# A change to a kernel

A Trainium2 kernel in raw Bass. Each change is traced through the code before it is run; then its result is given, and at the end why.

## The inputs

From the reference program:

~~~python
kernel_name = 'mk_conv_seq_d2_conv_nchw512_6e242d'
~~~

The reference program's inputs, by name, type and shape:

~~~text
x: float32 [2, 512, 48, 48]
L0_conv_gn_w: float32 [512]
L0_conv_gn_b: float32 [512]
L0_conv_qkv_w: float32 [1536, 512]
L0_conv_qkv_b: float32 [1536]
L0_conv_proj_w: float32 [512, 512]
L0_conv_proj_b: float32 [512]
L1_conv_Wq: float32 [576, 512]
L1_conv_Wk: float32 [576, 512]
L1_conv_Wv: float32 [512, 512]
L1_conv_Wout: float32 [512, 512]
L1_conv_bout: float32 [512]
~~~

## The kernel

This version passes the check below. Parts that the changes do not touch are left out, as marked.

~~~python
from contextlib import ExitStack
import concourse.bass as bass
from concourse import mybir
F32 = mybir.dt.float32
F32R = mybir.dt.float32r
ALU = mybir.AluOpType
ACT = mybir.ActivationFunctionType
AX = mybir.AxisListType
P = 128
B, C, HW = 2, 512, 48 * 48
T = B * HW
CT = C // P
D = 64
PAIRS = C // (2 * D)
GROUP = C // 32
CH = 384
NCH = T // CH
TT = CH // P
KT = HW // P
JB = HW // CH
KC = KT // 3
SLOTS = 2 * KC
NB = B * PAIRS * JB
SCALE = float(D) ** -0.5
GN_EPS = 1e-5
SHIFT_DVE = 208
EXP_LAG = 8
PV_LAG = SLOTS + 5
PV_COUNTS = [2, 2, 2, 2, 1, 2, 1, 1, 2, 1, 1, 1]
PV_TILES = [list(range(sum(PV_COUNTS[:v]), sum(PV_COUNTS[:v + 1]))) for v in range(SLOTS)]
DEN_AT = SLOTS - KT // 2
LAST_USE = [max(max(v for v in range(SLOTS) if set(PV_TILES[v]) & {3 * c, 3 * c + 1, 3 * c + 2}),
                DEN_AT + (3 * c + 2) // 2) for c in range(KC)]
INVERT_AT = [0, 1, 2, 4, 5, 6]
PARTS = len(INVERT_AT)
def is_block(t, *numbers):
    return isinstance(t, int) and t in numbers
def sb_(ctx, nc, name, shape, dt=F32):
    return ctx.enter_context(nc.sbuf_tensor(name, shape, dt))
def group_norm_stage(nc, x_sb, par, gmat, x_d):
    with ExitStack() as ctx:
# ... lines 42 to 48 left out
        aa = sb_(ctx, nc, "gn_scale", [P, B * CT])
        bb = sb_(ctx, nc, "gn_shift", [P, B * CT])
        pm = ctx.enter_context(nc.psum_tensor("gn_mean", [P, 512], F32))
        pv = ctx.enter_context(nc.psum_tensor("gn_pvar", [P, 512], F32))
        x_in = [ctx.enter_context(nc.semaphore(f"x_in{n}")) for n in range(B * CT)]
        stats = ctx.enter_context(nc.semaphore("stats"))
        mean_mm = ctx.enter_context(nc.semaphore("mean_mm"))
        var_mm = ctx.enter_context(nc.semaphore("var_mm"))
        dev_done = ctx.enter_context(nc.semaphore("dev_done"))
        var_done = ctx.enter_context(nc.semaphore("var_done"))
        root_done = ctx.enter_context(nc.semaphore("root_done"))
        step = ctx.enter_context(nc.semaphore("gn_step"))
        block = ctx.enter_context(nc.Block())
        N = B * CT
        @block.sync
        def _(sp):
            for n in range(N):
                b, c = divmod(n, CT)
                sp.dma_start(x_sb[:, c, b * HW:(b + 1) * HW],
                             x_d[c * P:(c + 1) * P, b * HW:(b + 1) * HW]).then_inc(x_in[n], 16)
        @block.tensor
        def _(pe):
            pe.wait_ge(stats, N)
            nc.tensor.matmul(pm[:, 0:N], gmat[:, :], mv[:, :, 0], start=True, stop=True).then_inc(mean_mm, 1)
            pe.wait_ge(dev_done, 1)
            nc.tensor.matmul(pv[:, 0:N], gmat[:, :], vv[:, :], start=True, stop=True).then_inc(var_mm, 1)
        @block.scalar
        def _(act):
            act.wait_ge(var_done, 1)
            nc.scalar.activation(sd[:, :], vv[:, :], ACT.Sqrt).then_inc(root_done, 1)
        @block.vector
        def _(dve):
            done = [0]
            def then(ins):
                done[0] += 1
                ins.then_inc(step, 1)
                return done[0]
            for n in range(N):
# ... lines 87 to 110 left out
            k = then(nc.vector.tensor_scalar(tmp[:, :], tmp[:, :], -0.5, 1.5, ALU.mult, ALU.add))
            dve.wait_ge(step, k)
            k = then(nc.vector.tensor_tensor(rs[:, :], rs[:, :], tmp[:, :], ALU.mult))
            dve.wait_ge(step, k)
            for b in range(B):
                s = slice(b * CT, (b + 1) * CT)
                k = then(nc.vector.tensor_tensor(aa[:, s], rs[:, s], par["gn_w"], ALU.mult))
            dve.wait_ge(step, k)
            k = then(nc.vector.tensor_tensor(tmp[:, :], aa[:, :], pm[:, 0:N], ALU.mult))
            dve.wait_ge(step, k)
            for b in range(B):
                s = slice(b * CT, (b + 1) * CT)
                k = then(nc.vector.tensor_tensor(bb[:, s], par["gn_b"], tmp[:, s], ALU.subtract))
            dve.wait_ge(step, k)
            for n in range(N):
                b, c = divmod(n, CT)
                xs = x_sb[:, c, b * HW:(b + 1) * HW]
                nc.vector.tensor_scalar(xs, xs, aa[:, n:n + 1], bb[:, n:n + 1], ALU.mult, ALU.add)
def load_stage(nc, loads):
    with ExitStack() as ctx:
        loaded = ctx.enter_context(nc.semaphore("const_loaded"))
        block = ctx.enter_context(nc.Block())
        @block.sync
        def _(sp):
            for dst, src in loads:
                sp.dma_start(dst, src).then_inc(loaded, 16)
            sp.wait_ge(loaded, 16 * len(loads))
def chunk_stage(nc, name, psum, bufs, src=None, out_proj=None, qkv=None):
    with ExitStack() as ctx:
        def sem(n):
            return ctx.enter_context(nc.semaphore(f"{name}_{n}"))
        xc, att, res, hl, vo = bufs["xc"], bufs["att"], bufs["res"], bufs["hl"], bufs["vo"]
        att_in = [sem(f"att_in{p}") for p in range(2)]
        res_in = [sem(f"res_in{p}") for p in range(2)]
        xc_ready = sem("xc_ready")
        out_mm = sem("out_mm")
        qk_mm = sem("qk_mm")
        v_mm = sem("v_mm")
        high_done = sem("high_done")
        low_done = sem("low_done")
        v_done = sem("v_done")
        q_stored, k_stored = sem("q_stored"), sem("k_stored")
        v_stored = [sem(f"v_stored{p}") for p in range(2)]
        x_stored = [sem(f"x_stored{p}") for p in range(2)]
        block = ctx.enter_context(nc.Block())
        MT = 2 * CT
        XR = CT if out_proj else 1
        def qk_bank(m):
            return psum[:, m % 4, 0:CH]
        def v_bank(p, tt):
            return psum[:, 4 + (TT * p + tt) % 2, 0:C]
        def out_bank(m):
            return psum[:, 6 + m % 2, 0:CH]
        @block.sync
        def _(sp):
            with sp.Fori(0, NCH // 2) as it:
                for p in range(2):
                    i = 2 * it + p
                    tok = bass.ds(i * CH, CH)
                    if out_proj:
                        sp.wait_ge(out_mm, CT * (2 * it))
                        sp.dma_start(att[p][:, :, :], out_proj["att"].rearrange("(c p) t -> p c t", p=P)[:, :, tok])\
                            .then_inc(att_in[p], 16)
                        sp.wait_ge(xc_ready, XR * (2 * it))
                        sp.dma_start(res[p][:, :, :], out_proj["res"].rearrange("(c p) t -> p c t", p=P)[:, :, tok])\
                            .then_inc(res_in[p], 16)
                for p in range(2):
                    i = 2 * it + p
                    tok = bass.ds(i * CH, CH)
                    if out_proj:
                        sp.wait_ge(xc_ready, XR * (i + 1))
                        sp.dma_start(out_proj["dst"].rearrange("(c p) t -> p c t", p=P)[:, :, tok], xc[p][:, :, :])\
                            .then_inc(x_stored[p], 16)
                    if qkv:
                        for half, stored in ((0, q_stored), (1, k_stored)):
                            sp.wait_ge(low_done, MT * i + CT * (half + 1))
                            sp.dma_start(
                                qkv["qk"].rearrange("m w p t -> p (m w) t")[:, half * MT:(half + 1) * MT, tok],
                                hl[half].rearrange("p m w t -> p (m w) t")).then_inc(stored, 16)
                        sp.wait_ge(v_done, TT * (i + 1))
                        sp.dma_start(qkv["v"][bass.ds(i * CH, CH), :].rearrange("(a p) d -> p a d", p=P),
                                     vo[p][:, :, :]).then_inc(v_stored[p], 16)
            for p in range(2):
                if out_proj:
                    sp.wait_ge(x_stored[p], 16 * (NCH // 2))
                if qkv:
                    sp.wait_ge(v_stored[p], 16 * (NCH // 2))
            if qkv:
                sp.wait_ge(q_stored, 16 * NCH)
                sp.wait_ge(k_stored, 16 * NCH)
        @block.tensor
        def _(pe):
            with pe.Fori(0, NCH // 2) as it:
                for p in range(2):
                    i = 2 * it + p
                    if out_proj:
                        pe.wait_ge(att_in[p], 16 * (it + 1))
                        for m in range(CT):
                            if m >= 2:
                                pe.wait_ge(xc_ready, XR * i + m - 1)
                            for c in range(CT):
                                mm = nc.tensor.matmul(out_bank(m), out_proj["w"][:, c, m * P:(m + 1) * P],
                                                      att[p][:, c, :], start=(c == 0), stop=(c == CT - 1))
                            mm.then_inc(out_mm, 1)
                    pe.wait_ge(xc_ready, XR * (i + 1))
                    if not qkv:
                        continue
                    for m in range(MT):
                        if m >= 4:
                            pe.wait_ge(low_done, MT * i + m - 3)
                        elif m == 0:
                            pe.wait_ge(low_done, MT * i)
                        for c in range(CT):
                            mm = nc.tensor.matmul(qk_bank(m), qkv["w"][:, c, m * P:(m + 1) * P], xc[p][:, c, :],
                                                  start=(c == 0), stop=(c == CT - 1 and not qkv["emb"]))
                        if qkv["emb"]:
                            e = qkv["emb"]
                            mm = nc.tensor.matmul(qk_bank(m), e["w"][:, m * P:(m + 1) * P],
                                                  e["x"][:, bass.ds(i * CH, CH)], start=False, stop=True)
                        mm.then_inc(qk_mm, 1)
                    for tt in range(TT):
                        if tt >= 2:
                            pe.wait_ge(v_done, TT * i + tt - 1)
                        elif tt == 0:
                            pe.wait_ge(v_done, TT * i)
                        for c in range(CT):
                            mm = nc.tensor.matmul(v_bank(p, tt), xc[p][:, c, tt * P:(tt + 1) * P], qkv["wv"][:, c, :],
                                                  start=(c == 0), stop=(c == CT - 1))
                        mm.then_inc(v_mm, 1)
        @block.scalar
        def _(act):
            if not qkv:
                return
            with act.Fori(0, NCH // 2) as it:
                for p in range(2):
                    i = 2 * it + p
                    for m in range(MT):
                        half, mm = divmod(m, CT)
                        if mm == 0:
                            act.wait_ge((q_stored, k_stored)[half], 16 * i)
                        act.wait_ge(qk_mm, MT * i + m + 1)
                        high = hl[half][:, mm, 0, :].bitcast(F32R)
                        if qkv["bias"] is not None:
                            a = nc.scalar.activation(high, qk_bank(m), ACT.Identity, bias=qkv["bias"][:, m:m + 1])
                        else:
                            a = nc.scalar.activation(high, qk_bank(m), ACT.Copy)
                        a.then_inc(high_done, 1)
        @block.vector
        def _(dve):
            with dve.Fori(0, NCH // 2) as it:
                for p in range(2):
                    i = 2 * it + p
                    if out_proj:
                        dve.wait_ge(res_in[p], 16 * (it + 1))
                        dve.wait_ge(x_stored[p], 16 * it)
                        if qkv:
                            dve.wait_ge(v_mm, TT * (2 * it))
                        for m in range(CT):
                            dve.wait_ge(out_mm, CT * i + m + 1)
                            nc.vector.scalar_tensor_tensor(
                                out=xc[p][:, m, :], in0=out_bank(m), scalar=out_proj["bias"][:, m:m + 1],
                                in1=res[p][:, m, :], op0=ALU.add, op1=ALU.add).then_inc(xc_ready, 1)
                    else:
                        dve.wait_ge(v_mm, TT * (2 * it))
                        nc.vector.tensor_copy(xc[p][:, :, :], src[:, :, bass.ds(i * CH, CH)]).then_inc(xc_ready, 1)
                    if not qkv:
                        continue
                    for m in range(MT):
                        half, mm = divmod(m, CT)
                        dve.wait_ge(high_done, MT * i + m + 1)
                        high, low = hl[half][:, mm, 0, :], hl[half][:, mm, 1, :].bitcast(F32R)
                        if qkv["bias"] is not None:
                            d = nc.vector.scalar_tensor_tensor(out=low, in0=qk_bank(m), scalar=qkv["bias"][:, m:m + 1],
                                                               in1=high, op0=ALU.add, op1=ALU.subtract)
                        else:
                            d = nc.vector.tensor_tensor(low, qk_bank(m), high, ALU.subtract)
                        d.then_inc(low_done, 1)
                    for tt in range(TT):
                        if tt == 0:
                            dve.wait_ge(v_stored[p], 16 * it)
                        dve.wait_ge(v_mm, TT * i + tt + 1)
                        if qkv["bv"] is not None:
                            d = nc.vector.tensor_tensor(vo[p][:, tt, :], v_bank(p, tt), qkv["bv"][:, :], ALU.add)
                        else:
                            d = nc.vector.tensor_copy(vo[p][:, tt, :], v_bank(p, tt))
                        d.then_inc(v_done, 1)
def attention_stage(nc, name, psum, bufs, qk_d, v_d, att_d):
    with ExitStack() as ctx:
        def sem(n):
            return ctx.enter_context(nc.semaphore(f"{name}_{n}"))
# ... lines 301 to 321 left out
        stored = [sem(f"stored{p}") for p in range(2)]
        block = ctx.enter_context(nc.Block())
        def scored_count(g):
            return SLOTS + g + 1
# ... lines 326 to 489 left out
        def _(pool):
            pool.sem_inc(pool_shifted, SLOTS)
            with pool.Fori(0, NB // 2) as it:
                for par in range(2):
                    t = 2 * it + par
                    for e in range(2):
                        u = 2 * t + e
                        pool.wait_ge(folded, 2 * (u + 1))
                        pool.wait_ge(dve_shifted, shifted_count(KC * (u - 1) - 1))
                        pool.wait_ge(pool_shifted, shifted_count(KC * (u - 1) - 1))
                        pool.sem_inc(reducing, 1)
                        nc.gpsimd.partition_all_reduce(mx[e][:, :], fold[e][:, :], P, bass.bass_isa.ReduceOp.max)\
                            .then_inc(mx_ready, 1)
                        for c in range(KC):
                            pool.wait_ge(mx_ready, u + 1)
                            pool.wait_ge(copied, SLOTS * t + KC * e + c + 1)
                            shift_part(nc.gpsimd, chunk_of(par, KC * e + c), e, SHIFT_DVE, CH)\
                                .then_inc(pool_shifted, 1)
# ... lines 508 to 568 left out
def first_scores(pe, nc, psum, kst, qst, q_in, k_in, s, scored):
# ... lines 570 to 572 left out
    for k in range(3):
        for w in range(2):
            mm = nc.tensor.matmul(psum[:, 3 * s + k, 0:CH], kst[:, 0, (3 * s + k) * P:(3 * s + k + 1) * P],
                                  qst[0][:, 2 * w, :], start=(w == 0), stop=(w == 1))
    mm.then_inc(scored, 1)
def program(nc, x, params, qkv_w, qkv_bv, proj_w, w1, w1v, w1e, wout, emb, consts, out):
    def dram(name, shape, dt=F32):
        return nc.dram_tensor(name, shape, dt, kind="Internal").ap()
    qk_d = dram("qk_scratch", (2 * CT, 2, P, T))
    v_d = dram("v_scratch", (T, C))
    att_d = dram("att_scratch", (C, T))
    h_d = dram("h_scratch", (C, T))
    with ExitStack() as ctx:
        const_sb = sb_(ctx, nc, "const_sb", [P, 32 + P + P])
        par_sb = sb_(ctx, nc, "par_sb", [P, 2 * CT + 2 * CT + CT + CT])
        ones, sel, gmat = const_sb[:, 0:32], const_sb[:, 32:32 + P], const_sb[:, 32 + P:32 + 2 * P]
        load_stage(nc, [(const_sb[:, :], consts), (par_sb[:, :], params)])
        par = {"gn_w": par_sb[:, 0:CT], "gn_b": par_sb[:, CT:2 * CT], "qkv_b": par_sb[:, 2 * CT:4 * CT],
               "proj_b": par_sb[:, 4 * CT:5 * CT], "bout": par_sb[:, 5 * CT:6 * CT]}
        def weights(w):
            return w.rearrange("(c p) n -> p c n", p=P)
        def chunk_bufs(c2, stage, out_proj, qkv):
            def two(name, shape):
                return [sb_(c2, nc, f"{name}{i}_{stage}", shape) for i in range(2)]
            return {"xc": two("xc", [P, CT, CH]),
                    "att": two("attc", [P, CT, CH]) if out_proj else None,
                    "res": two("resc", [P, CT, CH]) if out_proj else None,
                    "hl": two("hl", [P, CT, 2, CH]) if qkv else None,
                    "vo": two("vo", [P, TT, C]) if qkv else None}
        def attention(layer):
            with ExitStack() as c2:
                psum = c2.enter_context(nc.psum_tensor(f"psum_att{layer}", [P, 8, 512], F32))
                def two(name, shape, dt=F32):
                    return [sb_(c2, nc, f"{name}{i}_{layer}", shape, dt) for i in range(2)]
                bufs = {"kst": sb_(c2, nc, f"kst_{layer}", [P, 2, HW], F32R), "qst": two("qst", [P, 4, CH], F32R),
                        "vst": sb_(c2, nc, f"vst_{layer}", [P, KT, P]), "prob": two("prob", [P, 2, KT, CH]),
                        "run": two("run", [P, 3, CH]), "fold": two("fold", [P, CH]), "mx": two("mx", [P, CH]),
                        "den": sb_(c2, nc, f"den_{layer}", [P, CH]), "dsp": sb_(c2, nc, f"dsp_{layer}", [P, CH]), "pvr": sb_(c2, nc, f"pvr_{layer}", [P, CH]),
                        "rec": sb_(c2, nc, f"rec_{layer}", [P, CH]), "ob": two("ob", [P, CH]),
                        "ones": ones, "sel": sel}
                attention_stage(nc, f"att{layer}", psum, bufs, qk_d, v_d, att_d)
        with ExitStack() as c1:
            x_sb = sb_(c1, nc, "x_sb", [P, CT, T])
            wq = sb_(c1, nc, "wq0", [P, CT, 3 * C])
            bv = sb_(c1, nc, "bv0", [P, C])
            load_stage(nc, [(wq[:, :, :], weights(qkv_w)), (bv[:, :], qkv_bv.partition_broadcast(P))])
            group_norm_stage(nc, x_sb, par, gmat, x)
            psum = c1.enter_context(nc.psum_tensor("psum_0", [P, 8, 512], F32))
            chunk_stage(nc, "l0", psum, chunk_bufs(c1, "l0", False, True), src=x_sb,
                        qkv={"w": wq[:, :, 0:2 * C], "wv": wq[:, :, 2 * C:3 * C], "bias": par["qkv_b"], "bv": bv,
                             "emb": None, "qk": qk_d, "v": v_d})
        attention(0)
        with ExitStack() as c1:
# ... lines 626 to 629 left out
            em = sb_(c1, nc, "em1", [P, T])
            load_stage(nc, [(wo[:, :, :], weights(proj_w)), (wq[:, :, :], weights(w1)), (wv[:, :, :], weights(w1v)),
                            (we[:, :], w1e), (em[:, 0:HW], emb), (em[:, HW:T], emb)])
            psum = c1.enter_context(nc.psum_tensor("psum_1", [P, 8, 512], F32))
            chunk_stage(nc, "l1", psum, chunk_bufs(c1, "l1", True, True),
                        out_proj={"w": wo, "bias": par["proj_b"], "att": att_d, "res": x, "dst": h_d},
                        qkv={"w": wq, "wv": wv, "bias": None, "bv": None, "emb": {"w": we, "x": em},
                             "qk": qk_d, "v": v_d})
        attention(1)
        with ExitStack() as c1:
            wo = sb_(c1, nc, "wo1", [P, CT, C])
            load_stage(nc, [(wo[:, :, :], weights(wout))])
            psum = c1.enter_context(nc.psum_tensor("psum_2", [P, 8, 512], F32))
            chunk_stage(nc, "l2", psum, chunk_bufs(c1, "l2", True, False),
                        out_proj={"w": wo, "bias": par["bout"], "att": att_d, "res": h_d, "dst": out})
def position_embedding(np):
    f = np.float32
    n, side = 16, 48
    lx = np.log2(np.maximum(np.arange(side * n), 1).astype(f))
    lx[0] = -2.0
    lx = lx.reshape(side, n).T * np.arange(1, n + 1, dtype=f)[:, None]
    freq = np.stack([np.cos(lx), np.sin(lx)], 1).reshape(2 * n, side, 1)
    xx = np.arange(0, n * side, dtype=f).reshape(side, n).T
    th = (np.arange(n, dtype=f) + f(0.5))[:, None] * xx / f(side * n) * f(6.283185307179586)
    time = np.stack([np.cos(th), np.sin(th)], 1).reshape(2 * n, 1, side)
    e = np.zeros((P, side, side), f)
    e[0:2 * n] = freq
    e[2 * n:4 * n] = time
    return e.reshape(P, side * side)
def constants(np):
    f = np.float32
    sel = np.zeros((P, P), f)
    for e in range(2):
        sel[64 * e, 64 * e:64 * e + 64] = 1
        sel[64 * e + 32, 64 * e:64 * e + 64] = 1
    g = np.kron(np.eye(P // GROUP, dtype=f), np.full((GROUP, GROUP), 1.0 / GROUP, f))
    return np.ascontiguousarray(np.concatenate([np.ones((P, 32), f), sel, g], 1))
def kernel(x, L0_conv_gn_w, L0_conv_gn_b, L0_conv_qkv_w, L0_conv_qkv_b, L0_conv_proj_w, L0_conv_proj_b,
# ... lines 668 to 671 left out
    def cols(v):
        return np.asarray(v).reshape(-1, P).T
    qkv_w = np.asarray(L0_conv_qkv_w).reshape(8, D, 3, C).transpose(3, 2, 0, 1).reshape(C, 3 * C)
    qkv_b = np.asarray(L0_conv_qkv_b).reshape(8, D, 3).transpose(2, 0, 1).reshape(3 * C)
    wqk = np.concatenate([np.asarray(L1_conv_Wq), np.asarray(L1_conv_Wk)], 1)
    we = np.zeros((P, 2 * C), np.float32)
# ... lines 678 to 692 left out
    ins = {k[3:]: nc.dram_tensor(k, v.shape, F32, kind="ExternalInput").ap() for k, v in arrays.items()}
    out = nc.dram_tensor("out_y", (C, T), F32, kind="ExternalOutput").ap()
# ... lines 695 to 699 left out
~~~

## The check

Each version is built for the chip and then run in the instruction-level simulator with its race detector on. The run must end, and the outputs must be finite and agree with the reference within bounds. A version can fail by a data race, a semaphore race, a deadlock, NaN or inf, wrong values, a read of memory that it has not written, or a refusal by the build. The simulator fills memory that was never written with NaN and refuses most reads of bytes that still belong to an earlier tile. The race detector takes semaphore waits and drains, with what follows from them, as order. Queue order serves between TensorE's matmuls and transposes, except in the row-tile case below; on another engine it does not order a compute instruction's write after an earlier compute instruction's read, whatever the distance. It also counts as data races, when nothing orders them, two engines on one PSUM bank and 32-partition quadrant, reads included; two matmuls from different row tiles of one tiling mode into one bank and quadrant; and two Pool instructions in which different Q7 cores both read or both write the same 16 partitions, the cores being counted from each operand's start partition. A wait on an engine's compute instruction covers its earlier compute instructions. Most reads of SBUF or PSUM bytes last written under another tensor's name are refused, padding included.

## Change 1, to the kernel above

~~~diff
--- before.py
+++ after.py
@@ -7,7 +7,8 @@
 ACT = mybir.ActivationFunctionType
 AX = mybir.AxisListType
 P = 128
-B, C, HW = 2, 512, 48 * 48
+SIDE = 48
+B, C, HW = 2, 512, SIDE * SIDE
 T = B * HW
 CT = C // P
 D = 64
@@ -37,7 +38,7 @@
     return isinstance(t, int) and t in numbers
 def sb_(ctx, nc, name, shape, dt=F32):
     return ctx.enter_context(nc.sbuf_tensor(name, shape, dt))
-def group_norm_stage(nc, x_sb, par, gmat, x_d):
+def group_norm_stage(nc, x_sb, aa, bb, par, gmat, x_d, others):
     with ExitStack() as ctx:
         st = sb_(ctx, nc, "gn_stats", [P, B * CT, JB, 6])
         mv = sb_(ctx, nc, "gn_mv", [P, B * CT, 2])
@@ -46,11 +47,10 @@
         sd = sb_(ctx, nc, "gn_sd", [P, B * CT])
         rs = sb_(ctx, nc, "gn_rstd", [P, B * CT])
         tmp = sb_(ctx, nc, "gn_tmp", [P, B * CT])
-        aa = sb_(ctx, nc, "gn_scale", [P, B * CT])
-        bb = sb_(ctx, nc, "gn_shift", [P, B * CT])
         pm = ctx.enter_context(nc.psum_tensor("gn_mean", [P, 512], F32))
         pv = ctx.enter_context(nc.psum_tensor("gn_pvar", [P, 512], F32))
         x_in = [ctx.enter_context(nc.semaphore(f"x_in{n}")) for n in range(B * CT)]
+        others_in = ctx.enter_context(nc.semaphore("others_in"))
         stats = ctx.enter_context(nc.semaphore("stats"))
         mean_mm = ctx.enter_context(nc.semaphore("mean_mm"))
         var_mm = ctx.enter_context(nc.semaphore("var_mm"))
@@ -66,8 +66,12 @@
                 b, c = divmod(n, CT)
                 sp.dma_start(x_sb[:, c, b * HW:(b + 1) * HW],
                              x_d[c * P:(c + 1) * P, b * HW:(b + 1) * HW]).then_inc(x_in[n], 16)
+                if n == 0:
+                    for dst, src in others:
+                        sp.dma_start(dst, src).then_inc(others_in, 16)
         @block.tensor
         def _(pe):
+            pe.wait_ge(others_in, 16 * len(others))
             pe.wait_ge(stats, N)
             nc.tensor.matmul(pm[:, 0:N], gmat[:, :], mv[:, :, 0], start=True, stop=True).then_inc(mean_mm, 1)
             pe.wait_ge(dev_done, 1)
@@ -121,179 +125,307 @@
             for b in range(B):
                 s = slice(b * CT, (b + 1) * CT)
                 k = then(nc.vector.tensor_tensor(bb[:, s], par["gn_b"], tmp[:, s], ALU.subtract))
-            dve.wait_ge(step, k)
-            for n in range(N):
-                b, c = divmod(n, CT)
-                xs = x_sb[:, c, b * HW:(b + 1) * HW]
-                nc.vector.tensor_scalar(xs, xs, aa[:, n:n + 1], bb[:, n:n + 1], ALU.mult, ALU.add)
-def load_stage(nc, loads):
-    with ExitStack() as ctx:
-        loaded = ctx.enter_context(nc.semaphore("const_loaded"))
-        block = ctx.enter_context(nc.Block())
-        @block.sync
-        def _(sp):
-            for dst, src in loads:
-                sp.dma_start(dst, src).then_inc(loaded, 16)
-            sp.wait_ge(loaded, 16 * len(loads))
-def chunk_stage(nc, name, psum, bufs, src=None, out_proj=None, qkv=None):
+def out_projection(nc, bank, w, att):
+    for c in range(CT):
+        mm = nc.tensor.matmul(bank, w[c], att[:, c, :], start=(c == 0), stop=(c == CT - 1))
+    return mm
+def qkv_stage(nc, name, psum, bufs, weights, qkv, norm=None, out_proj=None):
     with ExitStack() as ctx:
         def sem(n):
             return ctx.enter_context(nc.semaphore(f"{name}_{n}"))
         xc, att, res, hl, vo = bufs["xc"], bufs["att"], bufs["res"], bufs["hl"], bufs["vo"]
+        emb, bias, bv = qkv["emb"], qkv["bias"], qkv["bv"]
+        w_in = [sem(f"w_in{n}") for n in range(len(weights))]
         att_in = [sem(f"att_in{p}") for p in range(2)]
         res_in = [sem(f"res_in{p}") for p in range(2)]
         xc_ready = sem("xc_ready")
         out_mm = sem("out_mm")
         qk_mm = sem("qk_mm")
         v_mm = sem("v_mm")
+        summed = sem("summed")
         high_done = sem("high_done")
         low_done = sem("low_done")
         v_done = sem("v_done")
         q_stored, k_stored = sem("q_stored"), sem("k_stored")
         v_stored = [sem(f"v_stored{p}") for p in range(2)]
         x_stored = [sem(f"x_stored{p}") for p in range(2)]
+        emb_mm, emb_copied = sem("emb_mm"), sem("emb_copied")
+        emb_dve, emb_pool = sem("emb_dve"), sem("emb_pool")
         block = ctx.enter_context(nc.Block())
         MT = 2 * CT
-        XR = CT if out_proj else 1
         def qk_bank(m):
             return psum[:, m % 4, 0:CH]
         def v_bank(p, tt):
             return psum[:, 4 + (TT * p + tt) % 2, 0:C]
         def out_bank(m):
             return psum[:, 6 + m % 2, 0:CH]
+        def tokens(i):
+            return bass.ds(i * CH, CH)
+        def pairs_of_chunks(engine, pair):
+            pair(0, False)
+            with engine.Fori(1, NCH // 2 - 1) as it:
+                pair(it, False)
+            pair(NCH // 2 - 1, True)
+        def add_embedding(engine, m):
+            rows = bufs["emb_parts"][:, m, 0:SIDE].unsqueeze(2).broadcast_to([P, SIDE, SIDE])
+            cols = bufs["emb_parts"][:, m, SIDE:2 * SIDE].unsqueeze(1).broadcast_to([P, SIDE, SIDE])
+            return engine.tensor_tensor(bufs["emb_table"][:, m, :].rearrange("p (h w) -> p h w", h=SIDE),
+                                        rows, cols, ALU.add)
         @block.sync
         def _(sp):
-            with sp.Fori(0, NCH // 2) as it:
+            def load_att(i, p):
+                sp.dma_start(att[p][:, :, :], out_proj["att"].rearrange("(c p) t -> p c t", p=P)[:, :, tokens(i)])\
+                    .then_inc(att_in[p], 16)
+            def load_res(i, p):
+                sp.dma_start(res[p][:, :, :], out_proj["res"].rearrange("(c p) t -> p c t", p=P)[:, :, tokens(i)])\
+                    .then_inc(res_in[p], 16)
+            for n, (dst, src) in enumerate(weights):
+                if out_proj and n == out_proj["loads_at"]:
+                    load_att(0, 0)
+                    load_res(0, 0)
+                sp.dma_start(dst, src).then_inc(w_in[n], 16)
+            if out_proj:
+                load_att(1, 1)
+                load_res(1, 1)
+            def pair(it, last):
                 for p in range(2):
                     i = 2 * it + p
-                    tok = bass.ds(i * CH, CH)
                     if out_proj:
-                        sp.wait_ge(out_mm, CT * (2 * it))
-                        sp.dma_start(att[p][:, :, :], out_proj["att"].rearrange("(c p) t -> p c t", p=P)[:, :, tok])\
-                            .then_inc(att_in[p], 16)
-                        sp.wait_ge(xc_ready, XR * (2 * it))
-                        sp.dma_start(res[p][:, :, :], out_proj["res"].rearrange("(c p) t -> p c t", p=P)[:, :, tok])\
-                            .then_inc(res_in[p], 16)
-                for p in range(2):
-                    i = 2 * it + p
-                    tok = bass.ds(i * CH, CH)
-                    if out_proj:
-                        sp.wait_ge(xc_ready, XR * (i + 1))
-                        sp.dma_start(out_proj["dst"].rearrange("(c p) t -> p c t", p=P)[:, :, tok], xc[p][:, :, :])\
-                            .then_inc(x_stored[p], 16)
-                    if qkv:
-                        for half, stored in ((0, q_stored), (1, k_stored)):
-                            sp.wait_ge(low_done, MT * i + CT * (half + 1))
-                            sp.dma_start(
-                                qkv["qk"].rearrange("m w p t -> p (m w) t")[:, half * MT:(half + 1) * MT, tok],
-                                hl[half].rearrange("p m w t -> p (m w) t")).then_inc(stored, 16)
-                        sp.wait_ge(v_done, TT * (i + 1))
-                        sp.dma_start(qkv["v"][bass.ds(i * CH, CH), :].rearrange("(a p) d -> p a d", p=P),
-                                     vo[p][:, :, :]).then_inc(v_stored[p], 16)
+                        if not last:
+                            sp.wait_ge(out_mm, CT * (i + 1))
+                            load_att(i + 2, p)
+                        sp.wait_ge(xc_ready, CT * (i + 1))
+                        if not last:
+                            load_res(i + 2, p)
+                        sp.dma_start(out_proj["dst"].rearrange("(c p) t -> p c t", p=P)[:, :, tokens(i)],
+                                     xc[p][:, :, :]).then_inc(x_stored[p], 16)
+                    for half, stored in ((0, q_stored), (1, k_stored)):
+                        sp.wait_ge(low_done, MT * i + CT * (half + 1))
+                        sp.dma_start(qkv["qk"].rearrange("m w p t -> p (m w) t")[:, half * MT:(half + 1) * MT, tokens(i)],
+                                     hl[half].rearrange("p m w t -> p (m w) t")).then_inc(stored, 16)
+                    sp.wait_ge(v_done, TT * (i + 1))
+                    sp.dma_start(qkv["v"][tokens(i), :].rearrange("(a p) d -> p a d", p=P),
+                                 vo[p][:, :, :]).then_inc(v_stored[p], 16)
+            pairs_of_chunks(sp, pair)
             for p in range(2):
                 if out_proj:
                     sp.wait_ge(x_stored[p], 16 * (NCH // 2))
-                if qkv:
-                    sp.wait_ge(v_stored[p], 16 * (NCH // 2))
-            if qkv:
-                sp.wait_ge(q_stored, 16 * NCH)
-                sp.wait_ge(k_stored, 16 * NCH)
+                sp.wait_ge(v_stored[p], 16 * (NCH // 2))
+            sp.wait_ge(q_stored, 16 * NCH)
+            sp.wait_ge(k_stored, 16 * NCH)
         @block.tensor
         def _(pe):
-            with pe.Fori(0, NCH // 2) as it:
+            def out_tiles(i, p):
+                pe.wait_ge(att_in[p], 16 * (i // 2 + 1))
+                for m in range(CT):
+                    if m >= 2:
+                        pe.wait_ge(xc_ready, CT * i + m - 1)
+                    elif m == 0 and not is_block(i, 0):
+                        pe.wait_ge(xc_ready, CT * i)
+                    w = [out_proj["w"][:, c, m * P:(m + 1) * P] for c in range(CT)]
+                    out_projection(nc, out_bank(m), w, att[p]).then_inc(out_mm, 1)
+            if emb:
+                pe.wait_ge(w_in[emb["w_at"]], 16)
+                pe.wait_ge(w_in[emb["x_at"]], 16)
+                for m in range(MT):
+                    mm = nc.tensor.matmul(psum[:, 4 + m // 4, (m % 4) * P:(m % 4) * P + 2 * SIDE],
+                                          emb["w"][:, m * P:(m + 1) * P], emb["x"][:, :], start=True, stop=True)
+                mm.then_inc(emb_mm, 1)
+            if out_proj:
+                pe.wait_ge(w_in[out_proj["w_at"]], 16)
+                out_tiles(0, 0)
+            pe.wait_ge(w_in[qkv["w_at"]], 16)
+            def pair(it, last):
                 for p in range(2):
                     i = 2 * it + p
-                    if out_proj:
-                        pe.wait_ge(att_in[p], 16 * (it + 1))
-                        for m in range(CT):
-                            if m >= 2:
-                                pe.wait_ge(xc_ready, XR * i + m - 1)
-                            for c in range(CT):
-                                mm = nc.tensor.matmul(out_bank(m), out_proj["w"][:, c, m * P:(m + 1) * P],
-                                                      att[p][:, c, :], start=(c == 0), stop=(c == CT - 1))
-                            mm.then_inc(out_mm, 1)
-                    pe.wait_ge(xc_ready, XR * (i + 1))
-                    if not qkv:
-                        continue
+                    pe.wait_ge(xc_ready, CT * (i + 1))
                     for m in range(MT):
                         if m >= 4:
                             pe.wait_ge(low_done, MT * i + m - 3)
-                        elif m == 0:
+                        elif m == 0 and not is_block(i, 0):
                             pe.wait_ge(low_done, MT * i)
                         for c in range(CT):
                             mm = nc.tensor.matmul(qk_bank(m), qkv["w"][:, c, m * P:(m + 1) * P], xc[p][:, c, :],
-                                                  start=(c == 0), stop=(c == CT - 1 and not qkv["emb"]))
-                        if qkv["emb"]:
-                            e = qkv["emb"]
-                            mm = nc.tensor.matmul(qk_bank(m), e["w"][:, m * P:(m + 1) * P],
-                                                  e["x"][:, bass.ds(i * CH, CH)], start=False, stop=True)
+                                                  start=(c == 0), stop=(c == CT - 1))
                         mm.then_inc(qk_mm, 1)
+                    if out_proj and not (last and p == 1):
+                        out_tiles(i + 1, 1 - p)
+                    if is_block(i, 0):
+                        pe.wait_ge(w_in[qkv["wv_at"]], 16)
+                        if emb:
+                            pe.wait_ge(emb_copied, 1)
                     for tt in range(TT):
                         if tt >= 2:
                             pe.wait_ge(v_done, TT * i + tt - 1)
-                        elif tt == 0:
+                        elif tt == 0 and not is_block(i, 0):
                             pe.wait_ge(v_done, TT * i)
                         for c in range(CT):
                             mm = nc.tensor.matmul(v_bank(p, tt), xc[p][:, c, tt * P:(tt + 1) * P], qkv["wv"][:, c, :],
                                                   start=(c == 0), stop=(c == CT - 1))
                         mm.then_inc(v_mm, 1)
+            pairs_of_chunks(pe, pair)
         @block.scalar
         def _(act):
-            if not qkv:
-                return
-            with act.Fori(0, NCH // 2) as it:
+            if emb:
+                act.wait_ge(emb_mm, 1)
+                nc.scalar.activation(bufs["emb_parts"][:, :, :].rearrange("p (a m) t -> p a m t", a=2),
+                                     psum[:, 4:6, :].rearrange("p a (m t) -> p a m t", m=4)[:, :, :, 0:2 * SIDE],
+                                     ACT.Copy).then_inc(emb_copied, 1)
+            def pair(it, last):
                 for p in range(2):
                     i = 2 * it + p
                     for m in range(MT):
-                        half, mm = divmod(m, CT)
-                        if mm == 0:
+                        half, mt = divmod(m, CT)
+                        if mt == 0 and not is_block(i, 0):
                             act.wait_ge((q_stored, k_stored)[half], 16 * i)
-                        act.wait_ge(qk_mm, MT * i + m + 1)
-                        high = hl[half][:, mm, 0, :].bitcast(F32R)
-                        if qkv["bias"] is not None:
-                            a = nc.scalar.activation(high, qk_bank(m), ACT.Identity, bias=qkv["bias"][:, m:m + 1])
+                        high = hl[half][:, mt, 0, :].bitcast(F32R)
+                        if emb:
+                            act.wait_ge(summed, MT * i + m + 1)
+                            a = nc.scalar.activation(high, bufs["sum"][m % 2][:, :], ACT.Copy)
                         else:
-                            a = nc.scalar.activation(high, qk_bank(m), ACT.Copy)
+                            act.wait_ge(qk_mm, MT * i + m + 1)
+                            a = nc.scalar.activation(high, qk_bank(m), ACT.Identity, bias=bias[:, m:m + 1])
                         a.then_inc(high_done, 1)
+            pairs_of_chunks(act, pair)
+        @block.gpsimd
+        def _(pool):
+            if emb:
+                pool.wait_ge(emb_copied, 1)
+                for m in range(1, MT, 2):
+                    add_embedding(nc.gpsimd, m).then_inc(emb_pool, 1)
         @block.vector
         def _(dve):
-            with dve.Fori(0, NCH // 2) as it:
+            def input_chunk(i, p):
+                if out_proj:
+                    dve.wait_ge(res_in[p], 16 * (i // 2 + 1))
+                if not is_block(i, 0, 1):
+                    if out_proj:
+                        dve.wait_ge(x_stored[p], 16 * (i // 2))
+                    dve.wait_ge(v_mm, TT * (i - 1))
+                for c in range(CT):
+                    if out_proj:
+                        dve.wait_ge(out_mm, CT * i + c + 1)
+                        d = nc.vector.scalar_tensor_tensor(out=xc[p][:, c, :], in0=out_bank(c),
+                                                           scalar=out_proj["bias"][:, c:c + 1], in1=res[p][:, c, :],
+                                                           op0=ALU.add, op1=ALU.add)
+                    else:
+                        n = bass.ds(i // JB * CT + c, 1)
+                        d = nc.vector.tensor_scalar(xc[p][:, c, :], norm["x"][:, c, tokens(i)], norm["scale"][:, n],
+                                                    norm["shift"][:, n], ALU.mult, ALU.add)
+                    d.then_inc(xc_ready, 1)
+            if emb:
+                dve.wait_ge(emb_copied, 1)
+                for m in range(0, MT, 2):
+                    if m == 2:
+                        input_chunk(0, 0)
+                    add_embedding(nc.vector, m).then_inc(emb_dve, 1)
+            else:
+                input_chunk(0, 0)
+            def pair(it, last):
                 for p in range(2):
                     i = 2 * it + p
-                    if out_proj:
-                        dve.wait_ge(res_in[p], 16 * (it + 1))
-                        dve.wait_ge(x_stored[p], 16 * it)
-                        if qkv:
-                            dve.wait_ge(v_mm, TT * (2 * it))
-                        for m in range(CT):
-                            dve.wait_ge(out_mm, CT * i + m + 1)
-                            nc.vector.scalar_tensor_tensor(
-                                out=xc[p][:, m, :], in0=out_bank(m), scalar=out_proj["bias"][:, m:m + 1],
-                                in1=res[p][:, m, :], op0=ALU.add, op1=ALU.add).then_inc(xc_ready, 1)
-                    else:
-                        dve.wait_ge(v_mm, TT * (2 * it))
-                        nc.vector.tensor_copy(xc[p][:, :, :], src[:, :, bass.ds(i * CH, CH)]).then_inc(xc_ready, 1)
-                    if not qkv:
-                        continue
                     for m in range(MT):
-                        half, mm = divmod(m, CT)
-                        dve.wait_ge(high_done, MT * i + m + 1)
-                        high, low = hl[half][:, mm, 0, :], hl[half][:, mm, 1, :].bitcast(F32R)
-                        if qkv["bias"] is not None:
-                            d = nc.vector.scalar_tensor_tensor(out=low, in0=qk_bank(m), scalar=qkv["bias"][:, m:m + 1],
-                                                               in1=high, op0=ALU.add, op1=ALU.subtract)
+                        half, mt = divmod(m, CT)
+                        high, low = hl[half][:, mt, 0, :], hl[half][:, mt, 1, :].bitcast(F32R)
+                        if emb:
+                            if is_block(i, 0):
+                                dve.wait_ge((emb_dve, emb_pool)[m % 2], m // 2 + 1)
+                            dve.wait_ge(qk_mm, MT * i + m + 1)
+                            if not (is_block(i, 0) and m < 2):
+                                dve.wait_ge(low_done, MT * i + m - 1)
+                            nc.vector.tensor_tensor(bufs["sum"][m % 2][:, :], qk_bank(m),
+                                                    emb_of(i, m), ALU.add).then_inc(summed, 1)
+                            dve.wait_ge(high_done, MT * i + m + 1)
+                            nc.vector.tensor_tensor(low, bufs["sum"][m % 2][:, :], high, ALU.subtract)\
+                                .then_inc(low_done, 1)
                         else:
-                            d = nc.vector.tensor_tensor(low, qk_bank(m), high, ALU.subtract)
-                        d.then_inc(low_done, 1)
+                            dve.wait_ge(high_done, MT * i + m + 1)
+                            nc.vector.scalar_tensor_tensor(out=low, in0=qk_bank(m), scalar=bias[:, m:m + 1], in1=high,
+                                                           op0=ALU.add, op1=ALU.subtract).then_inc(low_done, 1)
+                    if not (last and p == 1):
+                        input_chunk(i + 1, 1 - p)
                     for tt in range(TT):
-                        if tt == 0:
+                        if tt == 0 and not is_block(i, 0, 1):
                             dve.wait_ge(v_stored[p], 16 * it)
                         dve.wait_ge(v_mm, TT * i + tt + 1)
-                        if qkv["bv"] is not None:
-                            d = nc.vector.tensor_tensor(vo[p][:, tt, :], v_bank(p, tt), qkv["bv"][:, :], ALU.add)
+                        if bv is not None and is_block(i, 0):
+                            dve.wait_ge(w_in[qkv["bv_at"]], 16)
+                        if bv is not None:
+                            d = nc.vector.tensor_tensor(vo[p][:, tt, :], v_bank(p, tt), bv[:, :], ALU.add)
                         else:
                             d = nc.vector.tensor_copy(vo[p][:, tt, :], v_bank(p, tt))
                         d.then_inc(v_done, 1)
+            def emb_of(i, m):
+                return bufs["emb_table"][:, m, bass.ds(i % JB * CH, CH)]
+            pairs_of_chunks(dve, pair)
+def output_stage(nc, name, psum, bufs, w, weights, bias, att_d, res_d, out_d):
+    with ExitStack() as ctx:
+        def sem(n):
+            return ctx.enter_context(nc.semaphore(f"{name}_{n}"))
+        xc, att, res = bufs["xc"], bufs["att"], bufs["res"]
+        w_in = sem("w_in")
+        att_in = [sem(f"att_in{p}") for p in range(2)]
+        res_in = [sem(f"res_in{p}") for p in range(2)]
+        out_mm, summed = sem("out_mm"), sem("summed")
+        stored = [sem(f"stored{p}") for p in range(2)]
+        block = ctx.enter_context(nc.Block())
+        def rows(d, i):
+            return d.rearrange("(c p) t -> p c t", p=P)[:, :, bass.ds(i * CH, CH)]
+        def bank(p, m):
+            return psum[:, CT * p + m, 0:CH]
+        @block.sync
+        def _(sp):
+            sp.dma_start(att[0][:, :, :], rows(att_d, 0)).then_inc(att_in[0], 16)
+            sp.dma_start(w[:, :, :], weights).then_inc(w_in, 16)
+            sp.dma_start(res[0][:, :, :], rows(res_d, 0)).then_inc(res_in[0], 16)
+            sp.dma_start(att[1][:, :, :], rows(att_d, 1)).then_inc(att_in[1], 16)
+            sp.dma_start(res[1][:, :, :], rows(res_d, 1)).then_inc(res_in[1], 16)
+            with sp.Fori(0, NCH // 2 - 1) as it:
+                for p in range(2):
+                    i = 2 * it + p
+                    sp.wait_ge(out_mm, CT * (i + 1))
+                    sp.dma_start(att[p][:, :, :], rows(att_d, i + 2)).then_inc(att_in[p], 16)
+                    sp.wait_ge(summed, CT * (i + 1))
+                    sp.dma_start(res[p][:, :, :], rows(res_d, i + 2)).then_inc(res_in[p], 16)
+        @block.scalar
+        def _(act):
+            with act.Fori(0, NCH // 2) as it:
+                for p in range(2):
+                    act.wait_ge(summed, CT * (2 * it + p + 1))
+                    act.dma_start(rows(out_d, 2 * it + p), xc[p][:, :, :]).then_inc(stored[p], 16)
+            for p in range(2):
+                act.wait_ge(stored[p], 16 * (NCH // 2))
+        @block.tensor
+        def _(pe):
+            pe.wait_ge(w_in, 16)
+            def pair(it):
+                for p in range(2):
+                    i = 2 * it + p
+                    pe.wait_ge(att_in[p], 16 * (it + 1))
+                    if not is_block(i, 0, 1):
+                        pe.wait_ge(summed, CT * (i - 1))
+                    for m in range(CT):
+                        out_projection(nc, bank(p, m), [w[:, c, m * P:(m + 1) * P] for c in range(CT)], att[p])\
+                            .then_inc(out_mm, 1)
+            pair(0)
+            with pe.Fori(1, NCH // 2) as it:
+                pair(it)
+        @block.vector
+        def _(dve):
+            def pair(it):
+                for p in range(2):
+                    i = 2 * it + p
+                    dve.wait_ge(res_in[p], 16 * (it + 1))
+                    if not is_block(i, 0, 1):
+                        dve.wait_ge(stored[p], 16 * it)
+                    for m in range(CT):
+                        dve.wait_ge(out_mm, CT * i + m + 1)
+                        nc.vector.scalar_tensor_tensor(out=xc[p][:, m, :], in0=bank(p, m), scalar=bias[:, m:m + 1],
+                                                       in1=res[p][:, m, :], op0=ALU.add, op1=ALU.add)\
+                            .then_inc(summed, 1)
+            pair(0)
+            with dve.Fori(1, NCH // 2) as it:
+                pair(it)
 def attention_stage(nc, name, psum, bufs, qk_d, v_d, att_d):
     with ExitStack() as ctx:
         def sem(n):
@@ -586,7 +718,6 @@
         const_sb = sb_(ctx, nc, "const_sb", [P, 32 + P + P])
         par_sb = sb_(ctx, nc, "par_sb", [P, 2 * CT + 2 * CT + CT + CT])
         ones, sel, gmat = const_sb[:, 0:32], const_sb[:, 32:32 + P], const_sb[:, 32 + P:32 + 2 * P]
-        load_stage(nc, [(const_sb[:, :], consts), (par_sb[:, :], params)])
         par = {"gn_w": par_sb[:, 0:CT], "gn_b": par_sb[:, CT:2 * CT], "qkv_b": par_sb[:, 2 * CT:4 * CT],
                "proj_b": par_sb[:, 4 * CT:5 * CT], "bout": par_sb[:, 5 * CT:6 * CT]}
         def weights(w):
@@ -613,49 +744,57 @@
                 attention_stage(nc, f"att{layer}", psum, bufs, qk_d, v_d, att_d)
         with ExitStack() as c1:
             x_sb = sb_(c1, nc, "x_sb", [P, CT, T])
+            scale, shift = sb_(c1, nc, "gn_scale", [P, B * CT]), sb_(c1, nc, "gn_shift", [P, B * CT])
             wq = sb_(c1, nc, "wq0", [P, CT, 3 * C])
             bv = sb_(c1, nc, "bv0", [P, C])
-            load_stage(nc, [(wq[:, :, :], weights(qkv_w)), (bv[:, :], qkv_bv.partition_broadcast(P))])
-            group_norm_stage(nc, x_sb, par, gmat, x)
+            group_norm_stage(nc, x_sb, scale, shift, par, gmat, x, [(const_sb[:, :], consts), (par_sb[:, :], params)])
             psum = c1.enter_context(nc.psum_tensor("psum_0", [P, 8, 512], F32))
-            chunk_stage(nc, "l0", psum, chunk_bufs(c1, "l0", False, True), src=x_sb,
-                        qkv={"w": wq[:, :, 0:2 * C], "wv": wq[:, :, 2 * C:3 * C], "bias": par["qkv_b"], "bv": bv,
-                             "emb": None, "qk": qk_d, "v": v_d})
+            w = weights(qkv_w)
+            qkv_stage(nc, "l0", psum, chunk_bufs(c1, "l0", False, True),
+                      [(wq[:, :, 0:2 * C], w[:, :, 0:2 * C]), (wq[:, :, 2 * C:3 * C], w[:, :, 2 * C:3 * C]),
+                       (bv[:, :], qkv_bv.partition_broadcast(P))],
+                      {"w": wq[:, :, 0:2 * C], "w_at": 0, "wv": wq[:, :, 2 * C:3 * C], "wv_at": 1,
+                       "bias": par["qkv_b"], "bv": bv, "bv_at": 2, "emb": None, "qk": qk_d, "v": v_d},
+                      norm={"x": x_sb, "scale": scale, "shift": shift})
         attention(0)
         with ExitStack() as c1:
             wo = sb_(c1, nc, "wo0", [P, CT, C])
             wq = sb_(c1, nc, "wq1", [P, CT, 2 * C])
             wv = sb_(c1, nc, "wv1", [P, CT, C])
             we = sb_(c1, nc, "we1", [P, 2 * C])
-            em = sb_(c1, nc, "em1", [P, T])
-            load_stage(nc, [(wo[:, :, :], weights(proj_w)), (wq[:, :, :], weights(w1)), (wv[:, :, :], weights(w1v)),
-                            (we[:, :], w1e), (em[:, 0:HW], emb), (em[:, HW:T], emb)])
+            em = sb_(c1, nc, "em1", [P, 2 * SIDE])
+            bufs = chunk_bufs(c1, "l1", True, True)
+            bufs["emb_parts"] = sb_(c1, nc, "emb_parts", [P, 2 * CT, 2 * SIDE])
+            bufs["emb_table"] = sb_(c1, nc, "emb_table", [P, 2 * CT, HW])
+            bufs["sum"] = [sb_(c1, nc, f"qk_sum{n}", [P, CH]) for n in range(2)]
             psum = c1.enter_context(nc.psum_tensor("psum_1", [P, 8, 512], F32))
-            chunk_stage(nc, "l1", psum, chunk_bufs(c1, "l1", True, True),
-                        out_proj={"w": wo, "bias": par["proj_b"], "att": att_d, "res": x, "dst": h_d},
-                        qkv={"w": wq, "wv": wv, "bias": None, "bv": None, "emb": {"w": we, "x": em},
-                             "qk": qk_d, "v": v_d})
+            qkv_stage(nc, "l1", psum, bufs,
+                      [(we[:, :], w1e), (em[:, :], emb), (wo[:, :, :], weights(proj_w)),
+                       (wq[:, :, :], weights(w1)), (wv[:, :, :], weights(w1v))],
+                      {"w": wq, "w_at": 3, "wv": wv, "wv_at": 4, "bias": None, "bv": None,
+                       "emb": {"w": we, "w_at": 0, "x": em, "x_at": 1}, "qk": qk_d, "v": v_d},
+                      out_proj={"w": wo, "w_at": 2, "loads_at": 3, "bias": par["proj_b"], "att": att_d, "res": x,
+                                "dst": h_d})
         attention(1)
         with ExitStack() as c1:
             wo = sb_(c1, nc, "wo1", [P, CT, C])
-            load_stage(nc, [(wo[:, :, :], weights(wout))])
             psum = c1.enter_context(nc.psum_tensor("psum_2", [P, 8, 512], F32))
-            chunk_stage(nc, "l2", psum, chunk_bufs(c1, "l2", True, False),
-                        out_proj={"w": wo, "bias": par["bout"], "att": att_d, "res": h_d, "dst": out})
+            output_stage(nc, "l2", psum, chunk_bufs(c1, "l2", True, False), wo, weights(wout), par["bout"], att_d,
+                         h_d, out)
 def position_embedding(np):
     f = np.float32
-    n, side = 16, 48
+    n, side = 16, SIDE
     lx = np.log2(np.maximum(np.arange(side * n), 1).astype(f))
     lx[0] = -2.0
     lx = lx.reshape(side, n).T * np.arange(1, n + 1, dtype=f)[:, None]
-    freq = np.stack([np.cos(lx), np.sin(lx)], 1).reshape(2 * n, side, 1)
+    freq = np.stack([np.cos(lx), np.sin(lx)], 1).reshape(2 * n, side)
     xx = np.arange(0, n * side, dtype=f).reshape(side, n).T
     th = (np.arange(n, dtype=f) + f(0.5))[:, None] * xx / f(side * n) * f(6.283185307179586)
-    time = np.stack([np.cos(th), np.sin(th)], 1).reshape(2 * n, 1, side)
-    e = np.zeros((P, side, side), f)
-    e[0:2 * n] = freq
-    e[2 * n:4 * n] = time
-    return e.reshape(P, side * side)
+    time = np.stack([np.cos(th), np.sin(th)], 1).reshape(2 * n, side)
+    e = np.zeros((P, 2 * side), f)
+    e[0:2 * n, 0:side] = freq
+    e[2 * n:4 * n, side:] = time
+    return e
 def constants(np):
     f = np.float32
     sel = np.zeros((P, P), f)
~~~

### Trace

1. The diff, in order.
 - `SIDE = 48`; HW stays 2304.
 - `group_norm_stage` takes `aa`, `bb` from outside. Constants load under `others_in`, and PE waits for them. The in-place normalise of `x_sb` goes.
 - `load_stage` and `chunk_stage` go; `out_projection` and `qkv_stage` come, with `w_in[n]`, `summed` and the `emb_*` semaphores. Bank roles stay: 0-3 qk, 4-5 v, 6-7 out.
 - Pairs are peeled: 0, Fori 1..4, 5. Loads run two chunks ahead, and out tiles one chunk ahead.
 - The embedding matmul becomes a table: `emb_parts`, `emb_table`, `sum`.
 - `output_stage` is new, with banks `CT * p + m`.
 - `program` and `position_embedding` are rewired.

2. Constants. Is anything read before it lands? Two DMAs add 16 each to `others_in`; PE waits 32, the full total, before `gmat` is read. DVE uses `par["gn_w"]` and `par["gn_b"]` in the printed tail, behind statistics that come back through PE's matmuls. The waits on `mean_mm` and `var_mm` lie in left-out lines of group_norm_stage, so that link is not visible here. Later stages read `ones`, `sel` and the biases after this block, in which PE waited.

3. `aa` and `bb`. The removed lines held `dve.wait_ge(step, k)` after the `bb` writes, and the reader is now the next block's `tensor_scalar`. A pointer scalar read with no wait behind its writer can be stale, per the Trainium skill's VectorE page. The boundary is the end of `nc.Block()`. The earlier version's last writes of `x_sb` carried no increment and were read by `tensor_copy` in the next block, and that version passed with the detector on, so the block's end supplies an order. The same order covers `bb`.

4. l0 input. `i // JB * CT + c` with JB = 6: i = 0 gives 0..3, i = 5 gives 0..3, i = 6 gives 4..7, i = 11 gives 4..7. These match `n = b * CT + c`. Each chunk now adds CT = 4 to `xc_ready`, and PE waits `CT * (i + 1)`. Is `xc` overwritten early? For chunk 2, `v_mm >= TT * 1 = 3`: chunk 0's V matmuls are done, and its qk matmuls precede them on PE. For chunk 11 it is 30, covering chunk 9.

5. Weights. l0: PE waits `w_in[0]` before qk and `w_in[1]` before v; DVE waits `w_in[2]` before `bv`. l1: PE waits 0, 1, 2, 3 and 4 at their first uses. Each semaphore has one DMA.

6. l1 loads. SP issues chunks 0 and 1 first. At i it waits `out_mm >= 4(i+1)` and loads att i+2, then waits `xc_ready >= 4(i+1)` and loads res i+2. i = 0 loads 2; i = 9 loads 11; pair 5 loads none: twelve in all. Could two DMAs on `att_in[p]` overlap? The second follows `out_mm`, whose matmuls followed the wait for the first. `res_in[p]` is chained the same way through `xc_ready`.

7. Out banks. `out_tiles(i)` at m = 0 waits `xc_ready >= 4i`, so banks 6 and 7 are empty; m = 2 waits 4i+1 and m = 3 waits 4i+2. `att_in` wants `16 * (i // 2 + 1)`: i = 2 gives 32, i = 11 gives 96. Six loads per parity give 96.

8. Does the new order deadlock? PE at i = 0: xc_ready 4, eight qk tiles, out tiles for 1, v for 0. DVE at i = 0: eight low parts, input chunk 1, v evacuation. Out tile 2 of chunk 1 waits xc_ready 5, which DVE gives after the low parts, whose matmuls were already issued. Chunk 2 on DVE needs x_stored[0] 16, stored by SP at i = 0 before its other waits, and res 2, loaded then too. ACT at i = 1 needs q_stored 16, and SP issues it after low_done 4 of chunk 0. Middle, i = 5: SP's step 4 waits v_done 15, which DVE gives before chunk 5's low parts. At i = 11 no next chunk is asked for. No cycle appears.

9. Embedding matmuls. Tile m goes to bank `4 + m // 4`, columns `(m % 4) * 128` to +96, each with start and stop. Does a later start destroy an earlier tile? The Trainium skill's PSUM page says the flag clears bits and leaves data, and nothing accumulates here. ACT waits `emb_mm` on the eighth, and reads exactly the 96 written columns of each tile. PE reaches v in banks 4-5 only after `emb_copied`.

10. Table. Even m comes from DVE, odd m from Pool, both after `emb_copied`, on disjoint rows. Pool reads and writes SBUF only, from partition 0, so each core keeps its own partitions. DVE at i = 0 waits `m // 2 + 1` on the right semaphore: m = 7 wants emb_pool 4, and Pool gives m = 1, 3, 5, 7. Each row holds 48 × 48 = 2304 elements; `i % JB * CH` ends at 1920 + 384 = 2304. `rows` vary along h and `cols` along w, as freq and time did formerly; the zero blocks in `e` keep them apart. Values agree apart from rounding.

11. `sum`. At m, DVE waits `low_done >= 8i + m - 1`, which is reached when tile m-2 is subtracted; that followed `high_done`, so ACT has read it. At i = 1, m = 0 the wait is 7, tile 6 of chunk 0. ACT waits `summed`, DVE's subtract waits `high_done`. PE's reuse of a bank at m = 4 waits low_done 8i+1, after the sum of tile 0 read it; m = 0 of a later chunk waits 8i. In l0, ACT's bank read precedes DVE's by `high_done`.

12. `hl`, `vo` and `xc` stores. ACT waits `q_stored` or `k_stored` at 16i; DVE's low follows through `high_done`. `vo[p]` waits `v_stored[p] >= 16 * it` from chunk 2. V banks: p = 0 gives 4, 5, 4; p = 1 gives 5, 4, 5; tt = 0 waits all earlier evacuations and tt = 2 waits the first of this chunk. End totals 96, 96 and 192 match.

13. `output_stage`. Chunk 2 refills banks 0-3 after `summed >= 4`, chunk 11 after 40, covering 9. SP reloads att after `out_mm` and res after `summed`, up to chunk 11. ACT stores after `summed`; DVE reuses xc[p] after `stored[p] >= 16 * it`, and ACT waits 96 at the end. `w_in` guards the weights.

14. Space in l1, bytes per partition: weights 36864, em 384, chunk buffers 73728, emb_parts 3072, table 73728, sums 3072, constants 1248: 192096, some 20 KiB under 208 KiB. `psum_1` takes the eight banks. Operands start at partition 0 and a VectorE instruction has one PSUM tensor at most. Floor division of loop expressions is builder ground that the printed lines do not settle.

15. Weighing: no fault was found. The riskiest new accesses are `scale`/`shift` across the block's end, closed by that end's order, and `sum`, closed by `dve.wait_ge(low_done, MT * i + m - 1)`. Residual risk lies in the left-out lines of group_norm_stage and register expressions. The forecast is a pass.

Verdict before the run: it passes the check (chance of passing: 88 in 100).

### Result

The version passed the check.

## Why change 1 passed

A near version failed with a data race:

~~~text
RaceCondition: Single-core race (core 0)
READ(bv0) without proper synchronization with prior op WRITE(bv0) that updates l0_w_in2 to 16, but this READ only waited on l0_w_in2 >= 0. The prior op is SDMA packets on HWDGE queue of SP (qSPDynamicHW) engines 0,1,2,3,4,5,6,7,8,9,10,11,12,13,14,15 (#12 on engine 0).
Prior Instruction I-188 :  SP DMACopy out=[dt.float32@bv0_set:[[512, 128], [1, 512]]] in=[dt.float32@in_qkv_bv_set:[[0, 128], [1, 512]]] queue=qSPDynamicHW mode=Copy oob_is_err=True cce_op=AluOpType.bypass single_packet=False ant_dge_precooked=True  update:S[l0_w_in2]+=16
[cut]
~~~

From that version to this one:

~~~diff
--- before.py
+++ after.py
@@ -349,4 +349,6 @@
                             dve.wait_ge(v_stored[p], 16 * it)
                         dve.wait_ge(v_mm, TT * i + tt + 1)
+                        if bv is not None and is_block(i, 0):
+                            dve.wait_ge(w_in[qkv["bv_at"]], 16)
                         if bv is not None:
                             d = nc.vector.tensor_tensor(vo[p][:, tt, :], v_bank(p, tt), bv[:, :], ALU.add)
@@ -753,5 +755,5 @@
                        (bv[:, :], qkv_bv.partition_broadcast(P))],
                       {"w": wq[:, :, 0:2 * C], "w_at": 0, "wv": wq[:, :, 2 * C:3 * C], "wv_at": 1,
-                       "bias": par["qkv_b"], "bv": bv, "emb": None, "qk": qk_d, "v": v_d},
+                       "bias": par["qkv_b"], "bv": bv, "bv_at": 2, "emb": None, "qk": qk_d, "v": v_d},
                       norm={"x": x_sb, "scale": scale, "shift": shift})
         attention(0)
~~~

A place where this could have broken, and where the near version did, is the bias `bv`. The removed `load_stage` ended in `sp.wait_ge(loaded, 16 * len(loads))`, so `wq` and `bv` had landed before their stage. `qkv_stage` instead issues each weight DMA on its own `w_in[n]`, and each reader must wait for it.

PE does so for `w_in[qkv["w_at"]]` and `w_in[qkv["wv_at"]]`. But `bv` is read by DVE in `nc.vector.tensor_tensor(vo[p][:, tt, :], v_bank(p, tt), bv[:, :], ALU.add)`. Its `v_mm` wait covers the earlier weights through PE, not the third DMA. The full 16 of an earlier DMA does not show that a later one's data landed.

The line that keeps it right is `dve.wait_ge(w_in[qkv["bv_at"]], 16)`, reached in chunk 0 before the first read, with `"bv_at": 2` naming the third entry of `weights`. Later chunks follow it on DVE.

The near version lacks both. Its message names I-188, the DMA that writes `bv0` and raises `l0_w_in2` to 16, and says the read waited only for `>= 0`. The reading instruction is cut off; it is likely that `tensor_tensor`.

On a chip. No chip run of this version is shown, and a pass in the simulator leaves that open.

The trace in hindsight. The forecast was right. Step 5 decided it: "DVE waits `w_in[2]` before `bv`", which is the wait the near version lacks. Recounted: step 6's twelve loads, step 9's columns, step 10's end at 2304, step 12's 96, 96 and 192, and step 14's sum of 192096 bytes hold.

Step 2 rested partly on left-out lines of `group_norm_stage`. Step 3 inferred the order at the end of a block from the passing kernel rather than from a stated rule. Step 14 left the floor division of loop expressions open. The pass settles these three for the check. Step 15 ranked `scale`/`shift` and `sum` as riskiest, whereas the near version broke at `bv`.

To carry over. When one load barrier is split into a semaphore per weight, list every engine that reads each loaded tensor and find that engine's ordered path to that tensor's own full count; a wait for an earlier DMA on the same queue does not cover a later one.
